# A change to a kernel

A Trainium2 kernel in raw Bass. Each change is traced through the code before it is run; then its result is given, and at the end why.

## The inputs

From the reference program:

~~~python
kernel_name = 'mk_seq_preln_d2_jaxref_r8_5f078e'
~~~

The reference program's inputs, by name, type and shape:

~~~text
L0_attn_x: float32 [4, 1024, 128]
L0_attn_Wq: float32 [1024, 128]
L0_attn_Wk: float32 [1024, 128]
L0_attn_Wv: float32 [1024, 128]
L0_attn_Wo: float32 [128, 1024]
L0_ffn_gate_w: float32 [8, 128]
L0_ffn_gate_b: float32 [8]
L0_ffn_expert_bias: float32 [8]
L0_ffn_w1: float32 [8, 128, 512]
L0_ffn_b1: float32 [8, 512]
L0_ffn_w2: float32 [8, 512, 128]
L0_ffn_b2: float32 [8, 128]
L1_attn_wq: float32 [128, 128]
L1_attn_w_down: float32 [128, 64]
L1_attn_wk_up: float32 [64, 128]
L1_attn_wv_up: float32 [64, 128]
L1_attn_wo: float32 [128, 128]
L1_ffn_gate_w: float32 [8, 128]
L1_ffn_w1: float32 [8, 128, 352]
L1_ffn_w2: float32 [8, 352, 128]
L1_ffn_w3: float32 [8, 128, 352]
L1_ffn_sw1: float32 [128, 192]
L1_ffn_sw2: float32 [192, 128]
L1_ffn_sw3: float32 [128, 192]
~~~

## The kernel

This version passes the check below. Parts that the changes do not touch are left out, as marked.

~~~python
from contextlib import ExitStack
import concourse.bass as bass
from concourse import mybir
ACT = mybir.ActivationFunctionType
ALU = mybir.AluOpType
AX_X = mybir.AxisListType.X
F32 = mybir.dt.float32
F32R = mybir.dt.float32r
BF16 = mybir.dt.bfloat16
I32 = mybir.dt.int32
U32 = mybir.dt.uint32
P = 128
D = 128
BATCH, SEQ = 4, 1024
TILES = SEQ // P
TOKENS = BATCH * SEQ
ALL_TILES = TOKENS // P
HALF = 512
LN_EPS = 1e-5
def ge(eng, sem, value):
    if isinstance(value, int) and value <= 0:
        return
    eng.wait_ge(sem, value)
def of(dram, index):
    if isinstance(index, int):
        return dram[index]
    names = "abcde"[:len(dram.shape) - 1]
    rest = " ".join(names[1:])
    return dram[bass.ds(index, 1)].rearrange(f"z {' '.join(names)} -> (z {names[0]}) {rest}")
class Kit:
    def __init__(self, nc, ctx, passed):
        self.nc, self.ctx, self.passed = nc, ctx, passed
    def scope(self, ctx):
        return Kit(self.nc, ctx, self.passed)
    def sb(self, name, shape, dt=F32):
        return self.ctx.enter_context(self.nc.sbuf_tensor(name, shape, dt))
    def ps(self, name, shape, dt=F32):
        return self.ctx.enter_context(self.nc.psum_tensor(name, shape, dt))
    def ge_apart(self, eng, sem, value):
# ... lines 40 to 176 stand in the diff
        for j in range(TILES):
            lead = max(0, j * P - half * HALF)
            if lead >= HALF:
                continue
            chunks.append((half, j, HALF - lead, at))
            at += 2 * (HALF - lead)
    return chunks, at
CHUNKS, P_COLS = chunk_plan()
# ... lines 185 to 191 stand in the diff
    DH = P // 2
    SEQ_BITS = PAIRS.bit_length() - 1
    with ExitStack() as ctx:
        k = kit.scope(ctx)
        xt = k.sb("a0_xt", [P, SEQ])
        xh = k.sb("a0_xh", [P, 2 * SEQ], F32R)
        xl = k.sb("a0_xl", [P, 2 * SEQ], F32R)
# ... lines 199 to 203 left out
        stage = k.sb("a0_stage", [P, 2, 2, SEQ], F32R)
        q_st = [k.sb(f"a0_q{i}", [P, 2, SEQ], F32R) for i in range(2)]
        kh_st = [k.sb(f"a0_kh{i}", [P, 2, SEQ], F32R) for i in range(2)]
        kl_st = [k.sb(f"a0_kl{i}", [P, 2, SEQ], F32R) for i in range(2)]
# ... lines 208 to 213 stand in the diff
        ot = k.sb("a0_ot", [P, SEQ])
# ... lines 215 to 220 stand in the diff
        wv_loaded = [sem(f"a0_wv_loaded{i}") for i in range(2)]
        wo_loaded = [sem(f"a0_wo_loaded{i}") for i in range(2)]
        w_high, w_split = sem("a0_w_high"), sem("a0_w_split")
        NAMES = ["k0", "k1", "q0", "q1", "v0", "v1"]
        proj = {n: sem(f"a0_proj_{n}") for n in NAMES}
        evac = {n: sem(f"a0_evac_{n}") for n in NAMES}
        high = {n: sem(f"a0_high_{n}") for n in NAMES[:4]}
        stacked = sem("a0_stacked")
        scored, tanh_done, exp_done, masked = (sem(f"a0_{n}") for n in ("scored", "tanh", "exp", "masked"))
        pv_done = [sem(f"a0_pv{i}") for i in range(2)]
        added = sem("a0_added")
        summed, recip, r_high, r_split = (sem(f"a0_{n}") for n in ("summed", "recip", "r_high", "r_split"))
# ... lines 233 to 241 left out
        xflat = x[:].rearrange("p t d -> p (t d)")
        def exists(u):
            return not isinstance(u, int) or 0 <= u < UNITS
        def chunk_of(buffer, i, cols=None):
            _, _, width, at = CHUNKS[i]
            a, b = cols or (0, width)
            return buffer[:, at:at + 2 * width].rearrange("p (h q) -> p h q", h=2)[:, :, a:b]
        def load_unit(sp, n, p):
            if not exists(n):
                return
            kit.ge_apart(sp, w_split, n - 1)
            sp.dma_start(w[p][:], of(w_dram, n & (PAIRS - 1))[:, 0:2, :]).then_inc(w_loaded[p], 16)
# ... lines 254 to 259 stand in the diff
            src = of(xt_dram, ((n >> SEQ_BITS) + 1) & (BATCH - 1))
            to = ((n + TILES) & (2 * TILES - 1)) * P
            for part_, x_ in ((1, xh), (2, xl)):
                sp.dma_start(x_[:, bass.ds(to, P)].bitcast(F32), src[part_][:, bass.ds(tile * P, P)])\
                    .then_inc(x_loaded, 16)
# ... lines 265 to 274 stand in the diff
                sp.dma_start(wo[p][:], of(w_dram, u & (PAIRS - 1))[:, 3, :]).then_inc(wo_loaded[p], 16)
            n, pn = u + 1, 1 - p
            if exists(n):
                kit.ge_apart(sp, proj["v1"], n - 1)
                sp.dma_start(wv[pn][:], of(w_dram, n & (PAIRS - 1))[:, 2, :]).then_inc(wv_loaded[pn], 16)
                sg = stage[:].bitcast(F32)
                A, B = slice(0, DH), slice(DH, P)
                for what, first, second in (("k", "k0", "k1"), ("q", "q0", "q1")):
                    kit.ge_apart(sp, evac[first], n + 1)
                    kit.ge_apart(sp, evac[second], n + 1)
                    if what == "q":
# ... lines 286 to 292 left out
                    for st, to, h, frm, hl in moves:
                        sp.dma_start(st[to, h, :].bitcast(F32), sg[frm, row, hl, :]).then_inc(stacked, 16)
            load_xt(sp, u + 1)
        def split_w(pool, n, p):
# ... lines 297 to 302 left out
            nc.gpsimd.tensor_tensor(wl[p][:], w[p][:, 0:2, :], wh[p][:].bitcast(F32),
                                    ALU.subtract).then_inc(w_split, 1)
        def pool_step(pool, u, p):
            for g in DIAGONAL_GROUPS:
                if exists(u):
                    kit.ge_apart(pool, exp_done, u * len(GROUPS) + g + 1)
                    for i in range(*GROUPS[g]):
                        blk = chunk_of(prob[p], i, (0, P))
                        last = nc.gpsimd.affine_select(out=blk, in_=blk, compare_op=ALU.is_ge, fill=0.0, base=0,
                                                       pattern=[[0, 2], [1, P]], channel_multiplier=-1)
                    last.then_inc(masked, 1)
                if g == 0:
                    split_w(pool, u + 2, p)
        def act_high(act, n, name):
# ... lines 317 to 322 left out
            nc.scalar.copy(stage[:, which, 0, half * HALF:(half + 1) * HALF], misc[:, half, :])\
                .then_inc(high[name], 1)
        def act_v(act, u, p, half):
# ... lines 326 to 328 left out
            nc.scalar.copy(v[p][:, half * (TILES // 2):(half + 1) * (TILES // 2), :].rearrange("p t d -> p (t d)"),
                           misc[:, half, :]).then_inc(evac[f"v{half}"], 1)
        def act_out(act, m, half):
            if not exists(m):
                return
            act.wait_ge(pv_done[half], m + 1)
            ge(act, wo_done[half], m)
# ... lines 336 to 341 stand in the diff
            g = 0
            for i in range(0, NCH, 2):
                both = (i, i + 1)
                for c in both:
                    if exists(u):
                        width = CHUNKS[c][2]
                        act.wait_ge(scored, u * NCH + c + 1)
                        nc.scalar.activation(chunk_of(prob[p], c), score_ps[:, c % 2, :, 0:width], ACT.Tanh,
                                             scale=scale / clamp).then_inc(tanh_done, 1)
# ... lines 351 to 357 left out
                if i + 2 == GROUPS[g][1]:
                    if exists(u):
                        a, (_, _, width, at) = CHUNKS[GROUPS[g][0]][3], CHUNKS[i + 1]
                        act.wait_ge(tanh_done, u * NCH + i + 2)
                        nc.scalar.activation(prob[p][:, a:at + 2 * width], prob[p][:, a:at + 2 * width], ACT.Exp,
                                             scale=clamp).then_inc(exp_done, 1)
                    g += 1
        def pe_scores(pe, u, p, i):
# ... lines 366 to 370 left out
            for h in range(2):
                for st in (kh_st, kl_st):
                    last = nc.tensor.matmul(score_ps[:, i % 2, h, 0:width], st[p][:, h, j * P:(j + 1) * P],
                                            q_st[p][:, h, q0:q0 + width], start=st is kh_st, stop=st is kl_st)
            last.then_inc(scored, 1)
        def pe_pv(pe, m, p, i):
            half, j, width, _ = CHUNKS[i]
            g = [g for g, (a, b) in enumerate(GROUPS) if a == i]
            if g and g[0] in DIAGONAL_GROUPS:
                pe.wait_ge(masked, m * 2 + DIAGONAL_GROUPS.index(g[0]) + 1)
            elif g:
                pe.wait_ge(exp_done, m * len(GROUPS) + g[0] + 1)
# ... lines 383 to 388 stand in the diff
                                      v[p][:, j, h * DH:(h + 1) * DH], chunk_of(prob[p], i)[:, h, :],
                                      start=j == 0, stop=j == last_j)
            if j == last_j:
                mm.then_inc(pv_done[half], 1)
        def pe_qk(pe, n, p, name):
# ... lines 394 to 399 stand in the diff
               {"q0": n + 1, "q1": n + 1, "k1": n - 2}.get(name, 0))
            cols = bass.ds(((n >> SEQ_BITS) & 1) * SEQ + half * HALF, HALF)
            terms = [(wh, xh), (wh, xl), (wl, xh)]
            for t, (ws, xs) in enumerate(terms):
                mm = nc.tensor.matmul(misc[:, half, :], ws[p][:, which, :], xs[:, cols],
                                      start=t == 0, stop=t == len(terms) - 1)
            mm.then_inc(proj[name], 1)
        def pe_v(pe, n, p, half):
            if exists(n + 1):
                pe.wait_ge(evac[f"q{half}"], n + 2)
# ... lines 410 to 416 stand in the diff
                mm = nc.tensor.matmul(misc[:, half, t * P:(t + 1) * P], xt[:, tile * P:(tile + 1) * P],
                                      wv[p][:], start=True, stop=True)
            mm.then_inc(proj[f"v{half}"], 1)
        def pe_sum(pe, m):
# ... lines 421 to 425 left out
            for half in range(2):
                for h in range(2):
                    row = 32 * (2 * half + h)
                    mm = nc.tensor.matmul(misc[row:row + 32, 0, :], ones[:, 0:32],
# ... lines 430 to 452 left out
        def pe_step(pe, u, p):
# ... lines 454 to 475 left out
        def dve_split(dve, n, name):
            which, half = "qk".index(name[0]), int(name[1])
            cols = slice(half * HALF, (half + 1) * HALF)
            dve.wait_ge(high[name], n + 1)
            nc.vector.tensor_tensor(stage[:, which, 1, cols], misc[:, half, :],
                                    stage[:, which, 0, cols].bitcast(F32), ALU.subtract).then_inc(evac[name], 1)
        def dve_adds(dve, m, p, g):
# ... lines 483 to 498 left out
            done = {0: 0, 1: 4, 2: 5, 3: 7}[g]
            for s, (kind, cols, a, b) in enumerate(steps):
                if kind == "acc":
                    dve.wait_ge(added, m * ADDS + done + s)
# ... lines 503 to 507 left out
        def dve_recip(dve, m):
            dve.wait_ge(summed, m + 1)
            ge(dve, bcast[1], m)
            nc.vector.reciprocal(rsum[:], misc[:, 0, :]).then_inc(recip, 1)
# ... lines 512 to 524 left out
        def dve_x_add(dve, m, half):
            dve.wait_ge(wo_done[half], m + 1)
            ge(dve, x_added[half], m)
            at = ((m >> SEQ_BITS) & (BATCH - 1)) * SEQ + half * HALF
            rows = xflat[:, bass.ds(at, HALF)]
            nc.vector.tensor_tensor(rows, rows, misc[:, half, :], ALU.add).then_inc(x_added[half], 1)
        def dve_step(dve, u, p):
# ... lines 532 to 536 left out
            for what, m, arg in order:
                if not exists(m):
                    continue
                if what == "norm":
                    dve_norm(dve, m, arg)
                elif what == "split":
                    dve_split(dve, m, arg)
                elif what == "x":
                    dve_x_add(dve, m, arg)
                elif what == "adds":
                    dve_adds(dve, m, p if m is u else 1 - p, arg)
                elif what == "recip":
                    dve_recip(dve, m)
                elif what == "r_high":
# ... lines 551 to 558 stand in the diff
                for par in range(2):
                    step(eng, it * 2 + (4 + par), par)
            for u in range(4 + 2 * looped, UNITS + 2):
                step(eng, u, u % 2)
# ... lines 563 to 585 stand in the diff
                    for h in range(2):
# ... lines 587 to 593 stand in the diff
QUADS = HEADS1 // QUAD
PARTS = 3
V_COLS, OUT_ROWS = 16, 32
class Projected:
    BUFS = 3
    ROWS = PARTS * PARTS * DH1
    def __init__(self, nc, kit):
        self.nc, self.kit = nc, kit
        self.part = [[kit.sb(f"p1_part{i}{par}", [P, PARTS, SEQ], BF16) for par in range(2)] for i in range(2)]
        self.values = [kit.sb(f"p1_values{par}", [P, QUADS, TILES, QUAD, V_COLS]) for par in range(2)]
        self.q_st = [kit.sb(f"a1_q{i}", [P, QUAD, SEQ], BF16) for i in range(self.BUFS)]
        self.k_st = [kit.sb(f"a1_k{i}", [P, QUAD, SEQ], BF16) for i in range(self.BUFS)]
        self.v_st = [kit.sb(f"a1_v{i}", [P, TILES, QUAD, V_COLS]) for i in range(self.BUFS)]
        self.identb = kit.sb("a1_identb", [P, P], BF16)
        self.page_mask = kit.sb("a1_page_mask", [P, P], BF16)
        self.ones_rows = kit.sb("a1_ones_rows", [PARTS, QUAD, SEQ], BF16)
        self.stored = [nc.alloc_semaphore(name=f"p1_stored{b}") for b in range(BATCH)]
        self.st_loaded = [nc.alloc_semaphore(name=f"a1_st_loaded{i}") for i in range(self.BUFS)]
# ... lines 612 to 615 left out
    def load_rows(self, sp, parts_dram, v_dram, n, b3):
        batch, quad = (n >> 2) & (BATCH - 1), n & (QUADS - 1)
        src = of(parts_dram, batch)
        for which, st in ((0, self.q_st), (1, self.k_st)):
            for a in range(PARTS):
                row0 = a * (PARTS * DH1)
                for b in range(PARTS):
                    part = a if which == 0 else b
                    rows = src[which * PARTS + part].rearrange("(g h d) t -> g d h t", g=QUADS, h=QUAD)
                    sp.dma_start(st[b3][row0 + b * DH1:row0 + (b + 1) * DH1, :, :], of(rows, quad))\
                        .then_inc(self.st_loaded[b3], 16)
        sp.dma_start(self.v_st[b3][:], of(of(v_dram, batch), quad)).then_inc(self.st_loaded[b3], 16)
def norm_project1(nc, kit, sem, x, ident, eps, wq_dram, wdown_dram, wk_dram, wv_dram, rope_dram, parts_dram, v_dram, kept):
    with ExitStack() as ctx:
        k = kit.scope(ctx)
        L = wdown_dram.shape[1]
# ... lines 632 to 636 left out
        stats = [k.sb(f"p1_stats{i}", [P, TILES, 6]) for i in range(2)]
        mv = [k.sb(f"p1_mv{i}", [P, TILES, 2]) for i in range(2)]
        std = [k.sb(f"p1_std{i}", [P, TILES]) for i in range(2)]
        rstd = [k.sb(f"p1_rstd{i}", [P, TILES]) for i in range(2)]
        xn = [k.sb(f"p1_xn{i}", [P, TILES, D]) for i in range(2)]
        xt = [k.sb(f"p1_xt{i}", [P, SEQ]) for i in range(2)]
# ... lines 643 to 645 left out
        turned = k.ps("p1_turned", [P, SEQ])
# ... lines 647 to 649 left out
        part, values = kept.part, kept.values
        rest = [k.sb(f"p1_rest{i}", [P, SEQ]) for i in range(2)]
        w_loaded, rope_loaded, v_set, masks_made = (sem(f"p1_{n}") for n in ("w_loaded", "rope_loaded", "v_set", "masks_made"))
        cleared, ones_made, ones_loaded = (sem(f"p1_{n}") for n in ("cleared", "ones_made", "ones_loaded"))
        stats_done, mv_done, std_done, rstd_done, xn_done = (sem(f"p1_{n}") for n in ("stats", "mv", "std", "rstd", "xn"))
        turn_done, xt_done, lat_done, lat_out, v_done, v_out = \
            (sem(f"p1_{n}") for n in ("turn", "xt", "lat", "lat_out", "v", "v_out"))
        projected, cos_done, sin_done, rot_done = (sem(f"p1_{n}") for n in ("projected", "cos", "sin", "rot"))
        hi_done, rest_done, mid_done, lo_done = (sem(f"p1_{n}") for n in ("hi", "rest", "mid", "lo"))
# ... lines 659 to 661 left out
        with nc.Block() as block:
            @block.sync
            def _(sp):
                for dst, frm in ((wd[:, 0, :], wdown_dram), (wd[:, 1, :], wdown_dram), (wq[:], wq_dram),
                                 (wk[0:L, :], wk_dram[:, 0, :]), (wk[L:P, :], wk_dram[:, 1, :]),
                                 (wv[0:L, :], wv_dram), (wv[L:P, :], wv_dram)):
                    sp.dma_start(dst, frm).then_inc(w_loaded, 16)
# ... lines 669 to 856 left out
def attention1(nc, kit, sem, ident, parts_dram, v_dram, kept, out, scale):
# ... lines 858 to 861 left out
    RING = 6
# ... lines 863 to 873 left out
        prob = [k.sb(f"a1_p{i}", [P, 2, HALF]) for i in range(RING)]
# ... lines 875 to 878 left out
        ot = k.sb("a1_ot", [P, 2, HALF])
        rs = k.sb("a1_rs", [P, TILES // 2, QUAD])
        score_ps = k.ps("a1_score", [P, 2, 2, HALF])
        out_ps = k.ps("a1_out", [P, HALF])
# ... lines 883 to 925 left out
        def load_unit(sp, n, b3, d3):
            if not exists(n):
                return
            kit.ge_apart(sp, pv_chunks, (n - BUFS + 1) * NCH)
            kept.load_rows(sp, parts_dram, v_dram, n, b3)
# ... lines 931 to 1095 left out
        def steps(eng, step):
            def plain(u):
                step(eng, u, u % BUFS, lambda k: (u + k) // BUFS)
            for u in (-1, 0):
                plain(u)
            looped = (UNITS - BUFS) // BUFS
            with eng.Fori(0, looped) as it:
                for i in range(BUFS):
                    step(eng, it * BUFS + (1 + i), (1 + i) % BUFS, lambda k, i=i: it + (1 + i + k) // BUFS)
            for u in range(1 + looped * BUFS, UNITS + 1):
                plain(u)
        with nc.Block() as block:
            @block.sync
            def _(sp):
                for b in range(1, BATCH):
                    sp.wait_ge(kept.stored[b], 16 * kept.STORES)
                steps(sp, sp_step)
            @block.gpsimd
            def _(pool):
                steps(pool, pool_step)
            @block.scalar
            def _(act):
                steps(act, act_step)
            @block.tensor
            def _(pe):
                steps(pe, pe_step)
            @block.vector
            def _(dve):
                nc.vector.memset(out_ps[:], 0.0).then_inc(out_cleared, 1)
                dve.sem_inc(rs_done, 1)
                steps(dve, dve_step)
# ... lines 1127 to 1131 left out
    def __init__(self, nc, kit, sem, tag, x, xt_all, w1_dram, w3_dram, w2_dram):
        self.nc = nc
        self.ROWS, self.NC = w2_dram.shape[:2]
        FF = w1_dram.shape[1]
        self.x, self.xt_all = x, xt_all
        self.w1, self.w3 = kit.sb(f"{tag}_w1", [P, FF]), kit.sb(f"{tag}_w3", [P, FF])
        self.w2 = kit.sb(f"{tag}_w2", [self.ROWS, self.NC, D])
        self.loads = [(self.w1, w1_dram), (self.w3, w3_dram), (self.w2, w2_dram)]
        self.silu = [kit.sb(f"{tag}_silu{i}", [self.ROWS, self.NC, HALF]) for i in range(2)]
        self.ht = [kit.sb(f"{tag}_ht{i}", [self.ROWS, self.NC, HALF]) for i in range(2)]
        self.h_ps = kit.ps(f"{tag}_h", [P, self.NC, HALF])
        self.g_ps = kit.ps(f"{tag}_g", [P, self.NC, HALF])
        self.y_ps = kit.ps(f"{tag}_y", [P, HALF])
        self.loaded = sem(f"{tag}_loaded")
        self.h_done, self.ht_done, self.silu_done, self.y_done, self.added = \
            (sem(f"{tag}_{n}") for n in ("h", "ht", "silu", "y", "added"))
# ... lines 1148 to 1181 left out
        rows = self.x[:].rearrange("p t d -> p (t d)")[:, n * HALF:(n + 1) * HALF]
        self.nc.vector.tensor_tensor(rows, rows, self.y_ps[:], ALU.add).then_inc(self.added, 1)
def dispatch(nc, kit, sem, tag, x, ident, eps, gate_dram, bias_dram, starts_dram, numbers_dram, choices, x_rows, w_loads,
             weights, tile_expert, tile_source, xt_all, shared, heads, wo_dram):
    E = gate_dram.shape[1]
# ... lines 1187 to 1196 left out
        bias = k.sb(f"{tag}_bias", [P, max(biases, 1), E])
# ... lines 1198 to 1200 left out
        stats = [k.sb(f"{tag}_stats{i}", [P, TILES, 6]) for i in range(2)]
        mv = [k.sb(f"{tag}_mv{i}", [P, TILES, 2]) for i in range(2)]
        std = [k.sb(f"{tag}_std{i}", [P, TILES]) for i in range(2)]
        rstd = [k.sb(f"{tag}_rstd{i}", [P, TILES]) for i in range(2)]
        xn = [[k.sb(f"{tag}_xn{c}{i}", [P, TILES, D + 1]) for i in range(2)] for c in range(choices)]
        xt = xt_all if xt_all is not None else k.sb(f"{tag}_xt", [P, TOKENS])
        logits = k.sb(f"{tag}_logits", [P, ALL_TILES, E])
        top = [k.sb(f"{tag}_top{c}", [P, ALL_TILES]) for c in range(choices)]
        shape = [P, TILES, E]
        at_max, left = k.sb(f"{tag}_at_max", shape), k.sb(f"{tag}_left", shape)
        first = k.sb(f"{tag}_first", [P, TILES])
# ... lines 1212 to 1214 left out
        base = [k.sb(f"{tag}_base{i}", [P, 1, E]) for i in range(BATCH + 1)]
# ... lines 1216 to 1229 left out
        turned = k.ps(f"{tag}_turned", [P, HALF])
        gate_ps = k.ps(f"{tag}_gate_ps", [P, HALF // E, E])[:, 0:TILES, :]
        rank_ps = k.ps(f"{tag}_rank_ps", [P, HALF // E, E])[:, 0:COLS + 1, :]
        loaded, numbers_loaded, starts_loaded, w_loaded = \
            (sem(f"{tag}_{n}") for n in ("loaded", "numbers_loaded", "starts_loaded", "w_loaded"))
        made, blank_made, cleared = (sem(f"{tag}_{n}") for n in ("made", "blank_made", "cleared"))
        stats_done, mv_done, std_done, rstd_done, xn_done, numbered, doubled = \
            (sem(f"{tag}_{n}") for n in ("stats", "mv", "std", "rstd", "xn", "numbered", "doubled"))
        turn_done, xt_done, gated, chosen, ranked = (sem(f"{tag}_{n}") for n in ("turn", "xt", "gated", "chosen", "ranked"))
        logits_read, placed, counted, tails_done = (sem(f"{tag}_{n}") for n in ("logits_read", "placed", "counted", "tails"))
        scattered = [sem(f"{tag}_scattered{b}") for b in range(BATCH)]
        step, exp_in, exp_done = (sem(f"{tag}_{n}") for n in ("step", "exp_in", "exp"))
# ... lines 1242 to 1261 left out
            def _(sp):
                if heads is not None:
                    sp.dma_start(wo[:], wo_dram).then_inc(wo_loaded, 16)
                sp.dma_start(gate[:], gate_dram).then_inc(loaded, 16)
                if biases:
                    sp.dma_start(bias[:], bias_dram).then_inc(loaded, 16)
                sp.dma_start(numbers[:], numbers_dram).then_inc(numbers_loaded, 16)
                sp.dma_start(starts[:], starts_dram).then_inc(starts_loaded, 16)
                if shared is not None:
                    for to, frm in shared.loads:
                        sp.dma_start(to[:], frm).then_inc(shared.loaded, 16)
                for to, frm in w_loads:
                    sp.dma_start(to[:], frm).then_inc(w_loaded, 16)
                sp.wait_ge(blank_made, 2)
                sp.dma_start(x_rows[E * REGION:E * REGION + SPARE].rearrange("n p d -> p n d"), blank[:, E:, :])\
                    .then_inc(cleared, 16)
                sp.wait_ge(tails_done, 1)
                for e in range(E):
                    tail = sp.value_load(tails[0:1, e:e + 1], min_val=0, max_val=E * REGION * P - P)
                    sp.dma_start(x_flat[bass.ds(tail, P), :], blank[:, e, :]).then_inc(cleared, 16)
                sp.wait_ge(cleared, 16 * (E + 1))
                sp.wait_ge(w_loaded, 16 * len(w_loads))
# ... lines 1284 to 1560 left out
def expert_tiles(nc, kit, sem, tag, ident, N, tile_expert, tile_source, wa_all, wb_all, NC, gated, biased, x_rows, y_entries):
    E, A = wa_all.shape[1:]
# ... lines 1563 to 1566 left out
    XS, AHEAD = 4, 3
# ... lines 1568 to 1577 left out
        turned = [k.ps(f"{tag}_turned{i}", [P, HALF]) for i in range(2)]
# ... lines 1579 to 1581 left out
        x_loaded = [sem(f"{tag}_x_loaded{i}") for i in range(XS)]
        stored = [sem(f"{tag}_stored{i}") for i in range(XS)]
        entry_done = sem(f"{tag}_entry")
        turn_done, xst_done, wa_done, wb_done, h_done, silu_done, ht_done, y_done, y_out = \
            (sem(f"{tag}_{n}") for n in ("turn", "xst", "wa", "wb", "h", "silu", "ht", "y", "y_out"))
# ... lines 1587 to 1693 left out
        def steps(eng, step):
            for u in range(-1, START):
                step(eng, u, u % XS)
            looped = (N - AHEAD - START) // XS
            with eng.Fori(0, looped) as it:
                for i in range(XS):
                    step(eng, it * XS + (START + i), (START + i) % XS)
            for u in range(START + XS * looped, N + 1):
                step(eng, u, u % XS)
        with nc.Block() as block:
            @block.sync
            def _(sp):
                for n in range(AHEAD - 1):
                    load(sp, n, n)
                steps(sp, sp_step)
            @block.gpsimd
            def _(pool):
                steps(pool, pool_step)
                for r in range(XS):
                    pool.wait_ge(stored[r], 16 * ((N + XS - 1 - r) // XS))
            @block.tensor
            def _(pe):
                steps(pe, pe_step)
            @block.scalar
            def _(act):
                steps(act, act_step)
            @block.vector
            def _(dve):
                steps(dve, dve_step)
def add_entries(nc, kit, sem, tag, x, weights, entries_dram, choices, out):
    RING = 4
    with ExitStack() as ctx:
# ... lines 1726 to 1728 left out
        added, stored = sem(f"{tag}_added"), sem(f"{tag}_stored")
        per_part = 1 if weights is None else 2
        parts = [(b, c) for b in range(BATCH) for c in range(choices)]
        with nc.Block() as block:
            @block.sync
            def _(sp):
                for n, (b, c) in enumerate(parts):
                    ge(sp, added, (n - RING + 1) * per_part)
                    first = (c * ALL_TILES + b * TILES) * P
                    sp.dma_start(got[:, n % RING, :, :],
                                 entries_dram[first:first + SEQ, :].rearrange("(t p) d -> p t d", p=P))\
                        .then_inc(arrived[n % RING], 16)
            @block.scalar
            def _(act):
                if out is not None:
                    for b in range(BATCH):
                        act.wait_ge(added, (b + 1) * choices * per_part)
                        act.dma_start(out[b].rearrange("(t p) d -> p t d", p=P), x[:, b * TILES:(b + 1) * TILES, :])\
                            .then_inc(stored, 16)
                    act.wait_ge(stored, 16 * BATCH)
            @block.vector
            def _(dve):
                for n, (b, c) in enumerate(parts):
                    dve.wait_ge(arrived[n % RING], 16 * (n // RING + 1))
                    part = got[:, n % RING, :, :]
                    if weights is not None:
                        first = c * ALL_TILES + b * TILES
                        nc.vector.tensor_tensor(part, part, weights[:, first:first + TILES].unsqueeze(2)
                                                .to_broadcast([P, TILES, D]), ALU.mult).then_inc(added, 1)
                        dve.wait_ge(added, n * per_part + 1)
                    to = x[:, b * TILES:(b + 1) * TILES, :]
                    nc.vector.tensor_tensor(to, to, part, ALU.add).then_inc(added, 1)
def tiles_of_rows(choices, experts):
    return choices * ALL_TILES + experts - 1
def ffn(nc, kit, sem, n, choices, x, ident, eps, gate_dram, bias_dram, starts_dram, numbers_dram, wa_dram, wb_dram, NC,
        shared_w, heads, wo_dram, out):
    E = gate_dram.shape[1]
# ... lines 1766 to 1769 left out
    with ExitStack() as ctx:
# ... lines 1771 to 1777 left out
        with ExitStack() as gate_ctx:
# ... lines 1779 to 1781 left out
            dispatch(nc, g, sem, f"d{n}", x, ident, eps, gate_dram, bias_dram, starts_dram, numbers_dram, choices, x_rows,
                     [(wa_all, wa_dram), (wb_all, wb_dram)], weights, tile_expert, tile_source, xt_all, shared, heads, wo_dram)
        expert_tiles(nc, k, sem, f"e{n}", ident, N, tile_expert, tile_source, wa_all, wb_all, NC, gated, not gated, x_rows,
                     y_entries)
        add_entries(nc, k, sem, f"add{n}", x, weights, y_entries, choices, out)
def transformer_kernel(nc, x_in, l0_attn_w, gate0, gate0_bias, starts0, numbers0, wa_0, wb_0,
                       wq, w_down, wk_up, wv_up, wo, rope, gate1, starts1, numbers1,
                       wa_1, wb_1, sw1, sw3, sw2, out):
    DH0, CLAMP = 64, 50.0
    with ExitStack() as ctx:
        kit = Kit(nc, ctx, ctx.enter_context(nc.semaphore("passed")))
        def in_stage(stage, *args):
            taken = []
            def sem(name):
                taken.append(nc.alloc_semaphore(name=name))
                return taken[-1]
            stage(nc, kit, sem, *args)
            nc.clear_and_free_semaphores(taken)
            nc.all_engine_barrier()
        x = kit.sb("x", [P, ALL_TILES, D])
        ident = kit.sb("ident", [P, P])
        ones = kit.sb("ones", [P, 32])
        eps = kit.sb("eps", [P, 1])
# ... lines 1805 to 1813 stand in the diff
            with ExitStack() as kept_ctx:
                kept = Projected(nc, kit.scope(kept_ctx))
                in_stage(norm_project1, x, ident, eps, wq, w_down, wk_up, wv_up, rope, parts, values, kept)
                in_stage(attention1, ident, parts, values, kept, heads, DH1 ** -0.5)
                nc.clear_and_free_semaphores(kept.all_semaphores())
                nc.all_engine_barrier()
            in_stage(ffn, 1, 2, x, ident, eps, gate1, None, starts1, numbers1, wa_1, wb_1, 3, (sw1, sw3, sw2), heads, wo, out)
# ... lines 1821 to 1831 left out
def kernel(L0_attn_x, L0_attn_Wq, L0_attn_Wk, L0_attn_Wv, L0_attn_Wo, L0_ffn_gate_w, L0_ffn_gate_b,
# ... lines 1833 to 1851 left out
    def numbers(choices, experts):
        tiles = np.concatenate([np.arange(ALL_TILES), choices * ALL_TILES + np.arange(tiles_of_rows(choices, experts))])
# ... lines 1854 to 1886 left out
    for name, array in laid_out.items():
        array = np.ascontiguousarray(array)
        arrays[f"in_{name}"] = array
        args.append(nc.dram_tensor(f"in_{name}", array.shape, mybir.dt.from_np(array.dtype), kind="ExternalInput").ap())
# ... lines 1891 to 1894 left out
~~~

## The check

Each version is built for the chip and then run in the instruction-level simulator with its race detector on. The run must end, and the outputs must be finite and agree with the reference within bounds. A version can fail by a data race, a semaphore race, a deadlock, NaN or inf, wrong values, a read of memory that it has not written, or a refusal by the build. The simulator fills memory that was never written with NaN and refuses most reads of bytes that still belong to an earlier tile.

## Change 1, to the kernel above

~~~diff
--- before.py
+++ after.py
@@ -40,137 +40,6 @@
         ge(eng, sem, value)
         if not isinstance(value, int):
             eng.sem_inc(self.passed, 1)
-def load_residual(nc, kit, sem, x_dram, x, ident, ones, eps):
-    loaded, made = sem("x_loaded"), sem("consts_made")
-    with nc.Block() as block:
-        @block.sync
-        def _(sp):
-            for b in range(BATCH):
-                sp.dma_start(x[:, b * TILES:(b + 1) * TILES, :],
-                             x_dram[b].rearrange("(t p) d -> p t d", p=P)).then_inc(loaded, 16)
-            sp.wait_ge(loaded, 16 * BATCH)
-        @block.gpsimd
-        def _(pool):
-            nc.gpsimd.memset(ident[:], 0.0).then_inc(made, 1)
-            nc.gpsimd.memset(ones[:], 1.0).then_inc(made, 1)
-            nc.gpsimd.memset(eps[:], LN_EPS).then_inc(made, 1)
-            kit.ge_apart(pool, made, 3)
-            nc.gpsimd.affine_select(out=ident[:], in_=ident[:], compare_op=ALU.not_equal, fill=1.0, base=0,
-                                    pattern=[[1, P]], channel_multiplier=-1).then_inc(made, 1)
-            kit.ge_apart(pool, made, 4)
-class Norm:
-    def __init__(self, nc, kit, sem, tag, x):
-        self.nc, self.kit = nc, kit
-        self.xflat = x[:].rearrange("p t d -> p (t d)")
-        self.stats = kit.sb(f"{tag}_stats", [P, TILES, 6])
-        self.mv = kit.sb(f"{tag}_mv", [P, TILES, 2])
-        self.mv_all = kit.sb(f"{tag}_mv_all", [P, ALL_TILES, 2])
-        self.std = kit.sb(f"{tag}_std", [P, ALL_TILES])
-        self.rstd = kit.sb(f"{tag}_rstd", [P, ALL_TILES])
-        self.centred = kit.sb(f"{tag}_centred", [P, TILES, D])
-        self.xn = [kit.sb(f"{tag}_xn{i}", [P, TILES, D]) for i in range(2)]
-        self.stats_done, self.mv_done, self.kept = (sem(f"{tag}_{n}") for n in ("stats", "mv", "mv_kept"))
-        self.std_done, self.rstd_done = sem(f"{tag}_std"), sem(f"{tag}_rstd")
-        self.centred_done, self.xn_done = sem(f"{tag}_centred"), sem(f"{tag}_xn")
-    def dve_statistics(self, dve):
-        nc = self.nc
-        mv_flat = self.mv_all[:].rearrange("p t c -> p (t c)")
-        with dve.Fori(0, BATCH) as b:
-            for t in range(TILES):
-                last = nc.vector.bn_stats(self.stats[:, t, :], self.xflat[:, bass.ds(b * SEQ + t * D, D)])
-            last.then_inc(self.stats_done, 1)
-            self.kit.ge_apart(dve, self.stats_done, b + 1)
-            for t in range(TILES):
-                last = nc.vector.bn_aggr(self.mv[:, t, :], self.stats[:, t, :])
-            last.then_inc(self.mv_done, 1)
-            dve.wait_ge(self.mv_done, b + 1)
-            nc.vector.tensor_copy(mv_flat[:, bass.ds(b * (2 * TILES), 2 * TILES)],
-                                  self.mv[:].rearrange("p t c -> p (t c)")).then_inc(self.kept, 1)
-            dve.wait_ge(self.kept, b + 1)
-        dve.wait_ge(self.std_done, 1)
-        nc.vector.reciprocal(self.rstd[:], self.std[:]).then_inc(self.rstd_done, 1)
-        dve.wait_ge(self.rstd_done, 1)
-    def act_std(self, act, eps):
-        act.wait_ge(self.kept, BATCH)
-        self.nc.scalar.activation(self.std[:], self.mv_all[:, :, 1], ACT.Sqrt, bias=eps[:, 0:1])\
-            .then_inc(self.std_done, 1)
-    def dve_xn(self, dve, b, p):
-        nc = self.nc
-        shape = [P, TILES, D]
-        rows = self.xflat[:, bass.ds(b * SEQ, SEQ)].rearrange("p (t d) -> p t d", d=D)
-        mean = self.mv_all[:].rearrange("p t c -> p (t c)")[:, bass.ds(b * (2 * TILES), 2 * TILES)]\
-            .rearrange("p (t c) -> p t c", c=2)[:, :, 0:1]
-        nc.vector.tensor_tensor(self.centred[:], rows, mean.to_broadcast(shape), ALU.subtract)\
-            .then_inc(self.centred_done, 1)
-        dve.wait_ge(self.centred_done, b + 1)
-        nc.vector.tensor_tensor(self.xn[p][:], self.centred[:],
-                                self.rstd[:, bass.ds(b * TILES, TILES)].unsqueeze(2).to_broadcast(shape), ALU.mult)\
-            .then_inc(self.xn_done, 1)
-        dve.wait_ge(self.xn_done, b + 1)
-def layernorm(nc, kit, sem, tag, x, ident, eps, xt_dram):
-    with ExitStack() as ctx:
-        k = kit.scope(ctx)
-        norm = Norm(nc, k, sem, tag, x)
-        xt = [k.sb(f"{tag}_xt{i}", [P, SEQ]) for i in range(2)]
-        high = [k.sb(f"{tag}_high{i}", [P, SEQ], F32R) for i in range(2)]
-        low = [k.sb(f"{tag}_low{i}", [P, SEQ], F32R) for i in range(2)]
-        turned = [k.ps(f"{tag}_turned{i}", [P, SEQ]) for i in range(2)]
-        turn_done, xt_done, high_done, low_done = (sem(f"{tag}_{n}") for n in ("turn", "xt", "high", "low"))
-        stored = [sem(f"{tag}_stored{i}") for i in range(2)]
-        def in_pairs(eng, step):
-            with eng.Fori(0, BATCH // 2) as it:
-                for p in range(2):
-                    step(it, it * 2 + p, p)
-        with nc.Block() as block:
-            @block.vector
-            def _(dve):
-                dve.sem_inc(turn_done, 2)
-                norm.dve_statistics(dve)
-                def low_part(it, b, p):
-                    dve.wait_ge(high_done, b + 3)
-                    dve.wait_ge(stored[p], it * 48 + 48)
-                    nc.vector.tensor_tensor(low[p][:], xt[p][:], high[p][:].bitcast(F32), ALU.subtract)\
-                        .then_inc(low_done, 1)
-                with dve.Fori(0, BATCH // 2) as it:
-                    for p in range(2):
-                        dve.wait_ge(turn_done, it * 2 + p + 1)
-                        norm.dve_xn(dve, it * 2 + p, p)
-                    for p in range(2):
-                        low_part(it, it * 2 + p, p)
-            @block.scalar
-            def _(act):
-                norm.act_std(act, eps)
-                def step(it, b, p):
-                    act.wait_ge(turn_done, b + 3)
-                    act.wait_ge(stored[p], it * 48 + 48)
-                    nc.scalar.copy(xt[p][:], turned[p][:]).then_inc(xt_done, 1)
-                    nc.scalar.copy(high[p][:], turned[p][:]).then_inc(high_done, 1)
-                in_pairs(act, step)
-            @block.tensor
-            def _(pe):
-                pe.sem_inc(high_done, 2)
-                def step(it, b, p):
-                    pe.wait_ge(norm.xn_done, b + 1)
-                    pe.wait_ge(high_done, b + 1)
-                    for t in range(TILES):
-                        last = nc.tensor.transpose(turned[p][:, t * P:(t + 1) * P], norm.xn[p][:, t, :], ident[:])
-                    last.then_inc(turn_done, 1)
-                in_pairs(pe, step)
-            @block.sync
-            def _(sp):
-                for p in range(2):
-                    sp.sem_inc(stored[p], 48)
-                def step(it, b, p):
-                    out = of(xt_dram, b)
-                    sp.wait_ge(xt_done, b + 1)
-                    sp.dma_start(out[0], xt[p][:]).then_inc(stored[p], 16)
-                    sp.wait_ge(high_done, b + 3)
-                    sp.dma_start(out[1], high[p][:].bitcast(F32)).then_inc(stored[p], 16)
-                    sp.wait_ge(low_done, b + 1)
-                    sp.dma_start(out[2], low[p][:].bitcast(F32)).then_inc(stored[p], 16)
-                in_pairs(sp, step)
-                for p in range(2):
-                    sp.wait_ge(stored[p], 48 * (1 + BATCH // 2))
 def chunk_plan():
     chunks, at = [], 0
     for half in range(2):
@@ -185,7 +54,7 @@
 NCH = len(CHUNKS)
 GROUPS = [(0, 4), (4, 6), (6, 8), (8, 12)]
 DIAGONAL_GROUPS = (0, 3)
-def attention0(nc, kit, sem, x, xt_dram, w_dram, ones, scale, clamp):
+def attention0(nc, kit, sem, x_dram, x, ident, ones, eps, xt_dram, w_dram, scale, clamp):
     PAIRS = w_dram.shape[0]
     UNITS = BATCH * PAIRS
     assert PAIRS == TILES
@@ -208,6 +77,7 @@
         v = [k.sb(f"a0_v{i}", [P, TILES, P]) for i in range(2)]
         prob = [k.sb(f"a0_p{i}", [P, P_COLS]) for i in range(2)]
         part = k.sb("a0_part", [P, 2, SEQ])
+        xn = [part[:, i, :].rearrange("p (t d) -> p t d", d=D) for i in range(2)]
         rsum = k.sb("a0_rsum", [P, HALF])
         rhl = k.sb("a0_rhl", [P, 2, HALF], F32R)
         spread = k.sb("a0_spread", [P, 2, P], F32R)
@@ -215,6 +85,18 @@
         score_ps = k.ps("a0_score", [P, 2, 2, HALF])
         out_ps = k.ps("a0_out", [P, 2, HALF])
         misc = k.ps("a0_misc", [P, 2, HALF])
+        assert P_COLS == 3 * (BATCH - 1) * SEQ
+        kept = [[prob[1][:, (3 * (b - 1) + what) * SEQ:(3 * (b - 1) + what + 1) * SEQ] for what in range(3)]
+                for b in range(1, BATCH)]
+        stats = ot[:, 0:6 * ALL_TILES].rearrange("p (t c) -> p t c", c=6)
+        mv = ot[:, 6 * ALL_TILES:8 * ALL_TILES].rearrange("p (t c) -> p t c", c=2)
+        std, rstd = ot[:, 8 * ALL_TILES:9 * ALL_TILES], ot[:, 9 * ALL_TILES:10 * ALL_TILES]
+        turned = out_ps[:].rearrange("p h c -> p (h c)")
+        in_loaded = [sem(f"a0_in_loaded{b}") for b in range(BATCH)]
+        made, stats_done, mv_done, std_done, rstd_done, xn_done = \
+            (sem(f"a0_{n}") for n in ("made", "stats", "mv", "std", "rstd", "xn"))
+        turn_done, xt_done, xh_done, xl_done = (sem(f"a0_{n}") for n in ("turn", "xt", "xh", "xl"))
+        xt_stored = [sem(f"a0_xt_stored{b}") for b in range(BATCH)]
         x_loaded = sem("a0_x_loaded")
         xt_loaded = sem("a0_xt_loaded")
         w_loaded = [sem(f"a0_w_loaded{i}") for i in range(2)]
@@ -254,6 +136,9 @@
         def load_x(sp, n):
             if not exists(n):
                 return
+            if isinstance(n, int) and n == 0:
+                for b in range(1, BATCH):
+                    sp.wait_ge(xt_stored[b], 48)
             kit.ge_apart(sp, proj["q1"], n)
             kit.ge_apart(sp, x_loaded, n * 32 + 32)
             tile = n & (TILES - 1)
@@ -265,10 +150,14 @@
         def load_xt(sp, n):
             if not exists(n):
                 return
+            if isinstance(n, int) and n == 0:
+                sp.wait_ge(xt_stored[0], 16)
+                return
             kit.ge_apart(sp, proj["v1"], n)
             sp.dma_start(xt[:], of(xt_dram, (n >> SEQ_BITS) & (BATCH - 1))[0]).then_inc(xt_loaded, 16)
         def sp_step(sp, u, p):
-            load_x(sp, u + 1)
+            if not (isinstance(u, int) and u == -1):
+                load_x(sp, u + 1)
             load_unit(sp, u + 2, p)
             if exists(u):
                 kit.ge_apart(sp, wo_done[1], u - 1)
@@ -336,6 +225,9 @@
             nc.scalar.copy(ot[:, half * HALF:(half + 1) * HALF], out_ps[:, half, :]).then_inc(out_evac[half], 1)
         def act_step(act, u, p):
             act_out(act, u - 2, 1)
+            if isinstance(u, int) and u == 1:
+                for b in range(1, BATCH):
+                    act.wait_ge(xt_stored[b], 48)
             if exists(u):
                 ge(act, pv_done[1], u - 1)
                 ge(act, added, (u - 1) * ADDS)
@@ -383,6 +275,9 @@
             if j == 0:
                 ge(pe, out_evac[half], m)
                 ge(pe, evac["v1"], m + 1)
+                if isinstance(m, int) and m == 0:
+                    pe.wait_ge(xt_done, BATCH)
+                    pe.wait_ge(xl_done, BATCH)
             last_j = max(c[1] for c in CHUNKS if c[0] == half)
             for h in range(2):
                 mm = nc.tensor.matmul(out_ps[h * DH:(h + 1) * DH, half, HALF - width:HALF],
@@ -394,6 +289,9 @@
             which, half = "qk".index(name[0]), int(name[1])
             if name == "k0":
                 pe.wait_ge(x_loaded, ((n >> SEQ_BITS) << (SEQ_BITS + 5)) + 32)
+                if isinstance(n, int) and n == 0:
+                    pe.wait_ge(xh_done, 1)
+                    pe.wait_ge(xl_done, 1)
                 pe.wait_ge(w_split, n + 1)
                 ge(pe, x_added[0], n - 2)
             ge(pe, {"q0": evac["k0"], "q1": evac["k1"], "k1": x_added[1]}.get(name, evac["k0"]),
@@ -410,7 +308,10 @@
             else:
                 ge(pe, x_added[half], n - 1)
             if half == 0:
-                pe.wait_ge(xt_loaded, n * 16 + 16)
+                if isinstance(n, int) and n == 0:
+                    pe.wait_ge(xt_done, 1)
+                else:
+                    pe.wait_ge(xt_loaded, n * 16)
                 pe.wait_ge(wv_loaded[p], 16 * (n >> 1) + 16)
             for t in range(TILES // 2):
                 tile = half * (TILES // 2) + t
@@ -551,8 +452,58 @@
                     dve_r_high(dve, m)
                 else:
                     dve_r_low(dve, m)
-        def steps(eng, step):
-            for u in range(-1, 4):
+        def sp_store(sp, b):
+            for what, done in ((0, xt_done), (1, xh_done), (2, xl_done)):
+                if b == 0 and what > 0:
+                    continue
+                sp.wait_ge(done, b + 1)
+                frm = xt[:] if b == 0 else kept[b - 1][what]
+                sp.dma_start(xt_dram[b, what], frm).then_inc(xt_stored[b], 16)
+        def act_deviation(act, b):
+            tiles = slice(b * TILES, (b + 1) * TILES)
+            if b == 0:
+                act.wait_ge(made, 4)
+            act.wait_ge(mv_done, (b + 1) * TILES)
+            nc.scalar.activation(std[:, tiles], mv[:, tiles, 1], ACT.Sqrt, bias=eps[:, 0:1]).then_inc(std_done, 1)
+        def act_turned(act, b):
+            act.wait_ge(turn_done, b + 1)
+            high = xh[:, 0:SEQ] if b == 0 else kept[b - 1][1].bitcast(F32R)
+            nc.scalar.copy(high, turned).then_inc(xh_done, 1)
+            nc.scalar.copy(xt[:] if b == 0 else kept[b - 1][0], turned).then_inc(xt_done, 1)
+        def pe_turn(pe, b):
+            if b == 0:
+                pe.wait_ge(made, 4)
+            pe.wait_ge(xn_done, (b + 1) * TILES)
+            ge(pe, xt_done, b)
+            ge(pe, xl_done, b)
+            for t in range(TILES):
+                mm = nc.tensor.transpose(turned[:, t * P:(t + 1) * P], xn[b % 2][:, t, :], ident[:])
+            mm.then_inc(turn_done, 1)
+        def dve_statistics(dve, b):
+            dve.wait_ge(in_loaded[b], 16)
+            for t in range(b * TILES, (b + 1) * TILES):
+                nc.vector.bn_stats(stats[:, t, :], x[:, t, :]).then_inc(stats_done, 1)
+            for t in range(b * TILES, (b + 1) * TILES):
+                dve.wait_ge(stats_done, t + 1)
+                nc.vector.bn_aggr(mv[:, t, :], stats[:, t, :]).then_inc(mv_done, 1)
+        def dve_normed(dve, b):
+            tiles = slice(b * TILES, (b + 1) * TILES)
+            dve.wait_ge(std_done, b + 1)
+            nc.vector.reciprocal(rstd[:, tiles], std[:, tiles]).then_inc(rstd_done, 1)
+            dve.wait_ge(rstd_done, b + 1)
+            ge(dve, turn_done, b - 1)
+            for t in range(TILES):
+                at = b * TILES + t
+                nc.vector.tensor_scalar(xn[b % 2][:, t, :], x[:, at, :], mv[:, at, 0:1], rstd[:, at:at + 1],
+                                        ALU.subtract, ALU.mult).then_inc(xn_done, 1)
+        def dve_low(dve, b):
+            dve.wait_ge(xh_done, b + 1)
+            to, high = (xl[:, 0:SEQ], xh[:, 0:SEQ].bitcast(F32)) if b == 0 else (kept[b - 1][2].bitcast(F32R), kept[b - 1][1])
+            nc.vector.tensor_tensor(to, turned, high, ALU.subtract).then_inc(xl_done, 1)
+        def steps(eng, step, after_first):
+            step(eng, -1, 1)
+            after_first()
+            for u in range(0, 4):
                 step(eng, u, u % 2)
             looped = (UNITS - 5) // 2
             with eng.Fori(0, looped) as it:
@@ -563,23 +514,59 @@
         with nc.Block() as block:
             @block.sync
             def _(sp):
-                for part_, x_ in ((1, xh), (2, xl)):
-                    sp.dma_start(x_[:, 0:SEQ].bitcast(F32), xt_dram[0, part_]).then_inc(x_loaded, 16)
-                load_unit(sp, 0, 0)
-                steps(sp, sp_step)
+                for b in range(BATCH):
+                    sp.dma_start(x[:, b * TILES:(b + 1) * TILES, :],
+                                 x_dram[b].rearrange("(t p) d -> p t d", p=P)).then_inc(in_loaded[b], 16)
+                    if b == 0:
+                        load_unit(sp, 0, 0)
+                sp.sem_inc(x_loaded, 32)
+                def rest():
+                    for b in range(1, BATCH):
+                        sp_store(sp, b)
+                    load_x(sp, 0)
+                sp_store(sp, 0)
+                steps(sp, sp_step, rest)
                 sp.wait_ge(x_loaded, 32 * (UNITS + 1))
             @block.gpsimd
             def _(pool):
+                nc.gpsimd.memset(ident[:], 0.0).then_inc(made, 1)
+                nc.gpsimd.memset(ones[:], 1.0).then_inc(made, 1)
+                nc.gpsimd.memset(eps[:], LN_EPS).then_inc(made, 1)
+                pool.wait_ge(made, 3)
+                nc.gpsimd.affine_select(out=ident[:], in_=ident[:], compare_op=ALU.not_equal, fill=1.0, base=0,
+                                        pattern=[[1, P]], channel_multiplier=-1).then_inc(made, 1)
                 split_w(pool, 0, 0)
-                steps(pool, pool_step)
+                steps(pool, pool_step, lambda: None)
             @block.scalar
             def _(act):
-                steps(act, act_step)
+                def rest():
+                    for b in range(1, BATCH):
+                        act_deviation(act, b)
+                        act_turned(act, b)
+                act_deviation(act, 0)
+                act_turned(act, 0)
+                steps(act, act_step, rest)
             @block.tensor
             def _(pe):
-                steps(pe, pe_step)
+                def rest():
+                    for b in range(1, BATCH):
+                        pe_turn(pe, b)
+                pe_turn(pe, 0)
+                steps(pe, pe_step, rest)
             @block.vector
             def _(dve):
+                def rest():
+                    dve_normed(dve, 1)
+                    for b in range(2, BATCH):
+                        dve_statistics(dve, b)
+                        dve_low(dve, b - 1)
+                        dve_normed(dve, b)
+                    dve_low(dve, BATCH - 1)
+                    dve.wait_ge(turn_done, BATCH)
+                dve_statistics(dve, 0)
+                dve_normed(dve, 0)
+                dve_low(dve, 0)
+                dve_statistics(dve, 1)
                 nc.vector.memset(spread[:].bitcast(F32), 0.0).then_inc(spread_made, 1)
                 dve.wait_ge(spread_made, 1)
                 for half in range(2):
@@ -587,7 +574,7 @@
                         row = 32 * (2 * half + h)
                         nc.vector.memset(spread[row:row + 1, half, h * DH:(h + 1) * DH].bitcast(F32), 1.0)\
                             .then_inc(spread_made, 1)
-                steps(dve, dve_step)
+                steps(dve, dve_step, rest)
 PAGE = 32
 HEADS1, DH1 = 16, 8
 QUAD = 4
@@ -1805,9 +1792,7 @@
         xt0 = nc.dram_tensor("xt0", [BATCH, 3, P, SEQ], F32).ap()
         parts = nc.dram_tensor("qk_parts", [BATCH, 2 * PARTS, P, SEQ], BF16).ap()
         values = nc.dram_tensor("values", [BATCH, QUADS, P, TILES, QUAD, V_COLS], F32).ap()
-        in_stage(load_residual, x_in, x, ident, ones, eps)
-        in_stage(layernorm, "ln0", x, ident, eps, xt0)
-        in_stage(attention0, x, xt0, l0_attn_w, ones, DH0 ** -0.5, CLAMP)
+        in_stage(attention0, x_in, x, ident, ones, eps, xt0, l0_attn_w, DH0 ** -0.5, CLAMP)
         in_stage(ffn, 0, 1, x, ident, eps, gate0, gate0_bias, starts0, numbers0, wa_0, wb_0, 4, None, None, None, None)
         with ExitStack() as heads_ctx:
             heads = kit.scope(heads_ctx).sb("heads", [P, ALL_TILES, D])
~~~

### Trace

1. Hunks in order.
- `load_residual`, `Norm` and `layernorm` go, with their stage barriers.
- `attention0` takes `x_dram`, `ident`, `eps`.
- `xn` becomes two views of `part`.
- `kept` aliases `prob[1]`; `stats`, `mv`, `std`, `rstd` alias `ot`; `turned` aliases `out_ps`; new semaphores.
- `load_x(0)` waits on `xt_stored[1..3]`. `load_xt(0)` only waits. `sp_step(-1)` skips `load_x`.
- `act_step(1)` waits on `xt_stored[1..3]`.
- `pe_pv` (m=0), `pe_qk` (n=0) and `pe_v` get new waits; the `xt_loaded` value drops to `n * 16`.
- New helpers; `steps` runs `after_first` after step −1.
- The block bodies carry the load and the norm. Two stage calls go.

2. Sizes. Half 0 has widths 512, 384, 256, 128 = 1280. Half 1 has 4×512 + 1280 = 3328. Doubled, 9216 = 3·3·1024, so the assert holds. The `ot` views end at column 320 of 1024. `turned` spans both banks of `out_ps`; each transpose writes 128 columns inside one bank. No new memory. New semaphores number 18, against the 256 on the core, of which some are reserved and some already held; the full count of the stage is left out. `tensor_scalar` takes two fp32 pointer scalars. `dve_low` has one PSUM tensor input.

3. Removed barriers. They ordered `x`, `ident`, `ones`, `eps` and `xt_dram`. Now `in_loaded[b] >= 16` covers `x`, one DMA per semaphore. `made >= 4` covers `eps` on ACT and `ident`, `ones` on PE. `x_loaded` is seeded with `sp.sem_inc(x_loaded, 32)`. `load_x(0)` waits for 32 and adds 32; the end value is 32·33, matching `32 * (UNITS + 1)`. `pe_qk` k0 at n=0 needs 32, at n=8 needs 256+32, as before.

4. `xt_loaded`. `load_xt(0)` no longer increments. After `load_xt(n)` the value is 16n: 16 for n=1, 496 for n=31. `pe_v` waits `n * 16`, which matches. Can `load_xt(1)` overwrite `xt` while `sp_store(0)` still reads it? `sp.wait_ge(xt_stored[0], 16)` in `load_xt(0)` comes earlier on SP and closes that. `xt_dram[0, 1]` and `[0, 2]` are never written now. `load_x` reads batch `((n >> 3) + 1) & 3`, which is 0 for n = 24..31. Who wrote those bytes? `sp_store` skips them: `if b == 0 and what > 0: continue`. So at n=24 the DMA copies never-written DRAM into `xh`, `xl` columns `((24 + 8) & 15) * P` = 0 onward. `pe_qk` for n=24..31 reads columns from `(3 & 1) * SEQ`, so the values feed no matmul. This is still a read of unwritten DRAM, met late.

5. Norm chain, batch 0. DVE: `bn_stats` ×8, `bn_aggr` each after `stats_done >= t + 1`, so `mv_done` = 8. ACT waits `mv_done >= 8`, Sqrt, `std_done` = 1. DVE reciprocal, waits `rstd_done`, 8 `tensor_scalar`, `xn_done` = 8. PE waits `xn_done >= 8` and writes `turned`, `turn_done` = 1. Each link has its wait.

6. `act_turned(0)`. After `turn_done >= 1`, ACT issues two reads of all of `turned`:
`nc.scalar.copy(high, turned).then_inc(xh_done, 1)`, then
`nc.scalar.copy(xt[:] ..., turned).then_inc(xt_done, 1)`.
Both read `out_ps`, both banks, 128 partitions, 1024 columns.

7. `dve_low(0)` follows `dve_normed(0)` on DVE. Its only wait is `dve.wait_ge(xh_done, b + 1)`. Then `nc.vector.tensor_tensor(to, turned, high, ALU.subtract)` reads the same two banks. Does anything keep this read apart from ACT's second copy? `xh_done` reaches 1 when the first copy completes, and the second copy has no wait in front of it, so it is starting at that point. DVE waits on `xt_done` nowhere in `dve_low`, and ACT does not wait on `xl_done`. DVE is idle at that wait, since `dve_normed(0)` finished before the transposes. Both engines therefore read the same bank × quadrant with nothing ordering them, and the timing lines them up. In the removed code, `low_part` read `xt[p]` from SBUF and `high` was the second copy, so ACT alone read `turned`. The Trainium skill, PSUM — Partial Sum Buffer, states that any two different engines on one bank and quadrant at once collide, ScalarE read against VectorE read included, and that colliding reads mostly return wrong data. This is a bank conflict at b=0, before step −1, and the same pair recurs for b = 1, 2, 3.

8. Reuse of `turned`. `pe_turn(b)` waits `xt_done >= b` and `xl_done >= b`; `xl_done` follows `xh_done`, so all three readers are done. `pe_pv(m=0)` waits for both at 4 before writing `out_ps`. These writes are closed.

9. `xn` reuse. `dve_normed(2)` writes `xn[0]` after `turn_done >= 1`, `dve_normed(3)` writes `xn[1]` after `turn_done >= 2`. `dve.wait_ge(turn_done, BATCH)` ends `rest` before the later uses of `part`; the body of `dve_adds` is partly left out.

10. `kept` in `prob[1]`. Stores wait on `xt_done`, `xh_done`, `xl_done` at b+1, three DMAs each, 48 in all. `act_step(1)` waits for 48 on each before the Tanh writes `prob[1]`; the Pool mask follows `exp_done`. `load_x(0)` waits the same before reading `xt_dram[1]`. `act_out(0)` writes `ot` after `pv_done`, which follows `xl_done >= 4`, after the last `dve_normed` on DVE's side through `xn_done` and `turn_done`.

11. Deadlock in the new order? PE: `pe_turn(0)`, step −1, `pe_turn(1..3)`. `pe_turn(1)` needs `dve_normed(1)`, which needs `act_deviation(1)` after ACT step −1; `mv_done` = 16 comes from `dve_statistics(1)` before DVE's steps. In `rest`, `dve_low(1)` needs `act_turned(1)`, which needs `pe_turn(1)`, which needs `xn_done` = 16: a chain with no cycle. `act_deviation(2)` needs `dve_statistics(2)`, issued before `dve_low(1)`. The contents of `pe_step` and `dve_step` at u=−1 are left out.

12. Weighing. The unordered ACT and DVE reads of `out_ps` in step 7 are met first, in batch 0 of the first stage, and no semaphore orders them on any schedule. The unwritten `xt_dram[0, 1:3]` read in step 4 comes only at n=24 and feeds no result. The forecast is a failure by PSUM bank conflict; the unwritten read ranks second, should read against read go unflagged.

Verdict before the run: it fails with a data race (chance of passing: 22 in 100).

### Result

The version failed with a data race.

~~~text
PsumBankConflict: PSUM bank conflict (core 0): DVE READ(a0_out) and the earlier Activation READ(a0_out) both use PSUM bank 4, partitions 0-31, and nothing orders them: the earlier instruction is Activation instruction #3 and engine DVE is only synchronized with Activation instructions through #2.
Prior Instruction I-647 : ACT TensorCopy out=[dt.float32@a0_xt_set:[[1024, 128], [1, 1024]]] in=[dt.float32@a0_out_set:[[1024, 128], [1, 1024]]]  update:S[a0_xt]++1
Current Instruction I-2600 : DVE TensorTensor wait:S[a0_xh]>=1 out=[dt.float32r@a0_xl_set:[[2048, 128], [1, 1024]]] in=[dt.float32@a0_out_set:[[1024, 128], [1, 1024]], dt.float32@a0_xh_set:[[2048, 128], [1, 1024]]] op=AluOpType.subtract  update:S[a0_xl]++1
~~~

## Trying a fix

Step 7 found this fault. DVE I-2600 waits only for `a0_xh`, while ACT I-647, Activation instruction #3, reads bank 4 for `a0_xt`; DVE is synchronized through #2. `dve_low` must also wait for `xt_done`, which covers every batch and keeps ACT's copy order.

~~~diff
--- before.py
+++ after.py
@@ -499,4 +499,5 @@
         def dve_low(dve, b):
             dve.wait_ge(xh_done, b + 1)
+            dve.wait_ge(xt_done, b + 1)
             to, high = (xl[:, 0:SEQ], xh[:, 0:SEQ].bitcast(F32)) if b == 0 else (kept[b - 1][2].bitcast(F32R), kept[b - 1][1])
             nc.vector.tensor_tensor(to, turned, high, ALU.subtract).then_inc(xl_done, 1)
~~~

Both ACT copies of a batch now finish before DVE reads `turned`. In the other direction, `pe_turn(b + 1)` waits for `xl_done`, and the next ACT copies wait for that turn. ACT needs nothing from this subtraction to reach `xt_done`, so no cycle arises, and no count changes. The unwritten `xt_dram[0, 1:3]` read of step 4 remains; its values feed no matmul, but a refusal of the copy itself is the main risk. Chance of passing: 77 in 100.

The patched version produced NaN or inf.

~~~text
NonfiniteError: xt0 has 16384 nan elements, 100%
~~~

### A second try, on top of the first

The first fault is gone, and another that it hid now shows: an unwritten read, which step 4 had found and step 12 ranked second. The message counts 16384 nan elements in `xt0`, which is 128·128, one `[P, P]` tile of `load_x`. At n=24 the source batch is ((24 >> 3) + 1) & 3 = 0, so the DMA reads `xt_dram[0, 1]` and `xt_dram[0, 2]`. The line `if b == 0 and what > 0:` in `sp_store` keeps both from ever being written. That no matmul uses the tile does not help, since the DMA itself is refused. A repair has to write both parts and have SP wait for all three stores, 48, before it goes on. Storing is chosen over skipping the loads, because a skip would change the counts of `x_loaded` inside a loop over a register value.

~~~diff
--- before.py
+++ after.py
@@ -152,5 +152,5 @@
                 return
             if isinstance(n, int) and n == 0:
-                sp.wait_ge(xt_stored[0], 16)
+                sp.wait_ge(xt_stored[0], 48)
                 return
             kit.ge_apart(sp, proj["v1"], n)
@@ -455,8 +455,7 @@
         def sp_store(sp, b):
             for what, done in ((0, xt_done), (1, xh_done), (2, xl_done)):
-                if b == 0 and what > 0:
-                    continue
                 sp.wait_ge(done, b + 1)
-                frm = xt[:] if b == 0 else kept[b - 1][what]
+                first = (xt[:], xh[:, 0:SEQ].bitcast(F32), xl[:, 0:SEQ].bitcast(F32))
+                frm = first[what] if b == 0 else kept[b - 1][what]
                 sp.dma_start(xt_dram[b, what], frm).then_inc(xt_stored[b], 16)
         def act_deviation(act, b):
~~~

Batch 0 now has all three parts in DRAM, so n=24 to 31 read written bytes. Three DMAs add 48 to `xt_stored[0]`, which SP awaits before later loads reuse columns 0 to 1023 of `xh` and `xl`. The new SP wait for `xl_done` needs only the first input load, already issued, so no cycle is expected. The bitcasts match those of `load_x`. What remains is a further fault in left-out lines, which seems unlikely. Chance of passing: 92 in 100.

The patched version passed the check.

The run confirms both repairs in the simulator; the patched version was not run on a chip. The patch cures both faults. It gives up the skipped stores of batch 0, and SP now waits for all three stores before it goes on. The forecast's "needs only the first input load" is false: `xl_done` also depends on Pool's constants, through `made >= 4` on ACT and PE.

## Why change 1 failed

The rule is in the Trainium skill, PSUM — Partial Sum Buffer: two engines may not use one bank × quadrant at once, even if both only read. By that page an overlap on a chip raises an error, the run completes with status 1004, and colliding reads mostly return wrong data; this version was not run on a chip.

The second rule is the check's: a DMA may not read unwritten DRAM, even for unused values. The removed `layernorm` stored `out[0]`, `out[1]` and `out[2]` for each batch.

The trace in hindsight. The forecast was right, and step 7 decided it. The result settles the doubt of step 12: read against read is flagged. The second fault, in step 4, was not reached in the first run. Steps 9 and 11 rested partly on left-out lines.

To carry over. When a change moves an operand from an SBUF copy to the PSUM tile itself, list every engine that reads or writes that bank in the same quadrants and check that semaphores order the new reader against each such access by another engine, before it or after it, not only against the copy whose data it needs. When a change drops a store, look for each later load of those bytes, even one whose values are unused.
